# A change to a kernel

A Trainium2 kernel in raw Bass. Each change is traced through the code before it is run; then its result is given, and at the end why.

## The inputs

From the reference program:

~~~python
kernel_name = 'mk_prb_d1_jaxref_r8_9cd6d6'
~~~

The reference program's inputs, by name, type and shape:

~~~text
L0_attn_x: float32 [32, 256, 128]
L0_attn_W_x: float32 [256, 128]
L0_attn_b_x: float32 [256]
L0_attn_W_g: float32 [256, 128]
L0_attn_b_g: float32 [256]
L0_attn_conv_w: float32 [256, 1, 3]
L0_attn_conv_b: float32 [256]
L0_attn_A_raw: float32 [256, 16]
L0_attn_B_ssm: float32 [256, 16]
L0_attn_C_ssm: float32 [256, 16]
L0_attn_W_dt: float32 [256, 128]
L0_attn_b_dt: float32 [256]
L0_attn_W_out: float32 [128, 256]
L0_attn_b_out: float32 [128]
L0_attn_ln_g: float32 [128]
L0_attn_ln_b: float32 [128]
L0_ffn_W1: float32 [8, 128, 512]
L0_ffn_b1: float32 [8, 512]
L0_ffn_W2: float32 [8, 512, 128]
L0_ffn_b2: float32 [8, 128]
~~~

## The kernel

This version passes the check below. Parts that the changes do not touch are left out, as marked.

~~~python
from contextlib import ExitStack
import concourse.bass as bass
from concourse import mybir
ALU = mybir.AluOpType
ACT = mybir.ActivationFunctionType
AX_X = mybir.AxisListType.X
F32 = mybir.dt.float32
F32R = mybir.dt.float32r
BF16 = mybir.dt.bfloat16
I32 = mybir.dt.int32
U32 = mybir.dt.uint32
P = 128
Q = 32
NQ = P // Q
FT = 256
# ... lines 16 to 19 left out
def ssm_moe_layer(nc, x, W_x, b_x, W_g, b_g, conv_w, conv_b, A_raw, B_ssm, C_ssm, W_dt, b_dt,
                  W_out, b_out, ln_g, ln_b, W1, b1, W2, b2, out):
    B, L, D = x.shape
    H, S = A_raw.shape
    E, _, DFF = W1.shape
    assert D == P and H % P == 0 and DFF % P == 0 and L % P == 0
    NTOK = B * L
    NT = NTOK // P
# ... lines 28 to 31 left out
    CH = 512
    NCH = NTOK // CH
    TPC = CH // P
    NG = P // NQ
# ... lines 36 to 42 stand in the diff
    XT8 = NT // 8
    GB = 4
    NGATE = B // GB
    FH = FT // P
# ... lines 47 to 49 left out
    with ExitStack() as ctx:
        def sb(name, shape, dt=F32):
            return ctx.enter_context(nc.sbuf_tensor(name, shape, dt))
        def sem(name):
            return ctx.enter_context(nc.semaphore(name))
        xs_dram = nc.dram_tensor("sorted_tokens", [ROWS, D], F32).ap()
        ys_dram = nc.dram_tensor("sorted_outputs", [ROWS, D], F32).ap()
        xn_dram = nc.dram_tensor("normalised_tokens", [NTOK, D], F32).ap()
        RA = sb("RA", [P, NTOK])
        RB = sb("RB", [P, HB, NTOK])
        RC = sb("RC", [P, HB, NTOK])
        XN = RA[:, :].rearrange("p (t d) -> p t d", d=D)
        UT = [RA[:, :].rearrange("p (g c) -> p g c", g=NG), RC[:, 0, :].rearrange("p (g c) -> p g c", g=NG)]
        YT = [RC[:, 1, :], RA[:, :]]
        INTRA = RB[:, 0, 0:NTOK // 2].rearrange("p (g m) -> p g m", m=2 * Q)
        NGRP = HB * NG
        INJ = RB[:, 1, 0:NGRP * NQ * S].rearrange("p (g m) -> p g m", m=NQ * S)
        READ = RB[:, 1, NGRP * NQ * S:NGRP * NQ * S + NPAIR * P].rearrange("p (r m) -> p r m", m=P)
        RR = sb("RR", [P, 7 * CH], F32R)
        NSLOT = 4
# ... lines 70 to 83 stand in the diff
        eb = [AR[:, (4 + s) * CH:(5 + s) * CH] for s in range(2)]
        junk = AR[:, 6 * CH:7 * CH]
        W2S = [AR[:, s * DFF:(s + 1) * DFF].rearrange("p (k d) -> p k d", k=KB) for s in range(3)]
        RAWX = sb("RAWX", [P, DFF])
        W1RAW = [AR[:, 3 * CH:4 * CH], AR[:, 9 * CH:10 * CH], AR[:, 10 * CH:11 * CH], RAWX[:, :]]
        def raw_slot(k):
            return k + 1 if k < 2 else 0 if k % 2 == 0 else 3
# ... lines 91 to 98 stand in the diff
        VC = sb("VC", [P, 8 + E * KB])
        bx, bg, bdt, cb = (VC[:, 2 * n:2 * n + 2] for n in range(4))
# ... lines 101 to 104 left out
        WoT = sb("WoT", [P, HB, D])
        b2s = sb("b2s", [P, 3, D])
        b2p = sb("b2p", [P, D])
        lng = sb("lng", [P, D])
        lnb = sb("lnb", [P, D])
        bo = sb("bo", [P, D])
        bor = sb("bor", [P, D])
        bop = sb("bop", [P, D], BF16)
# ... lines 113 to 147 left out
        def carve(region, n, dt=F32):
# ... lines 149 to 171 left out
        EX = carve(RC1, NS2).rearrange("p (b s j) -> p b s j", b=HB, s=S)
        ER = carve(RC1, HB * S * Q).rearrange("p (b s j) -> p b s j", b=HB, s=S)
# ... lines 174 to 188 left out
        VV = [batch(RB[:, 1, o4:], k) for o4 in (0, 2 * TH, TH, 3 * TH) for k in range(2)]
        assert NB8 == 8 and NG * P == NTOK // 2 and NG * NQ * S == NTOK // 4 and PPB * P == NTOK // 4
        PS = ctx.enter_context(nc.psum_tensor("PS", [P, 8, 512], F32))
        ps = [PS[:, n, :] for n in range(8)]
# ... lines 193 to 214 left out
        s_step = sem("pool_steps")
        s_step2 = sem("sync_steps")
# ... lines 217 to 243 left out
        s_needr = sem("blocks_needed_in_a_row")
# ... lines 245 to 252 left out
        s_ue = [sem(f"u_stored_{hb}") for hb in range(HB)]
# ... lines 254 to 259 left out
        s_earg = sem("exponents_ready")
        s_eexp = sem("decays_ready")
# ... lines 262 to 267 left out
        s_xs = sem("sorted_tile_loaded")
        s_tt = sem("sorted_tile_transposed")
        s_xtr = sem("sorted_tile_in_place")
        s_xlo = sem("sorted_tile_low_ready")
        s_m1 = [sem(f"expert_{n}_hidden") for n in "ab"]
        s_re = [sem(f"expert_{n}_relu") for n in "ab"]
# ... lines 274 to 276 left out
        s_yst = sem("expert_output_stored")
# ... lines 278 to 290 left out
        s_fo = sem("output_ready")
        s_out = sem("output_stored")
# ... lines 293 to 299 stand in the diff
        XSR = ROWS // P
        NZ = -(-XSR // ZR)
        YR = (ROWS - NTOK) // P
        NY = -(-YR // ZR)
        small = [(vrows[0:2, :], b_x.rearrange("(b p) -> b p", p=P)), (vrows[2:4, :], b_g.rearrange("(b p) -> b p", p=P)),
# ... lines 305 to 309 left out
                 (Cssm[:, :, :], C_ssm.rearrange("(b p) s -> p b s", p=P)),
                 (lng[:, :], ln_g.rearrange("(o d) -> o d", o=1).broadcast_to([P, D])),
# ... lines 312 to 317 stand in the diff
            eng.wait_ge(s_bnd, 1)
            return [0, *nc.values_load_multi_w_load_instructions(tsi[0:1, :], engines=(eng.engine,), min_val=1, max_val=MAXT)[1]]
# ... lines 320 to 326 stand in the diff
                sp.dma_start(dst, src, allow_slow_non_contiguous=True).then_inc(s_small, 16)
            sp.wait_ge(s_zero, 1)
            for n in range(NZ):
                w = min(ZR, XSR - n * ZR) * D
                sp.dma_start(xs_z[:, n * ZR * D:n * ZR * D + w], ZERO[:, 0:w]).then_inc(s_fill, 16)
            for n in range(NY):
                w = min(ZR, YR - n * ZR) * D
                sp.dma_start(ys_dram[NTOK:ROWS, :].rearrange("(p r) d -> p (r d)", p=P)[:, n * ZR * D:n * ZR * D + w],
# ... lines 335 to 345 left out
            def load_w2(k):
                sp.dma_start(W2S[k % 3], W2[k % E].rearrange("(k p) d -> p k d", p=P)).then_inc(s_w2[k % 3], 16)
                sp.dma_start(b2s[:, k % 3, :], b2[k % E:k % E + 1, :].broadcast_to([P, D])).then_inc(s_w2[k % 3], 16)
            for c in range(6):
# ... lines 350 to 372 stand in the diff
            load_w1(2)
            load_w1(3)
            load_w2(2)
            for g in range(E):
                if 1 <= g < E - 1:
                    sp.wait_ge(s_m2, bounds[g])
                    load_w2(g + 2)
                if 1 <= g <= E - 3:
                    if g == 1:
                        sp.wait_ge(s_ws, 3)
                    else:
# ... lines 384 to 405 stand in the diff
                load_x(n)
            sp.wait_ge(s_yps, PPB)
            sp.wait_ge(s_xnd, 16 * NCH)
# ... lines 409 to 428 left out
        def _(pool):
# ... lines 430 to 434 left out
            nc.gpsimd.memset(identity[:, :], 0.0).then_inc(s_const, 1)
# ... lines 436 to 452 left out
            for q in range(QT):
                pool.wait_ge(s_nmr, q + 1)
                for t in range(PIECES[q], PIECES[q + 1] - NACT[q]):
                    ins = nc.gpsimd.tensor_scalar(XN[:, t, :], XN[:, t, :], mean[:, t:t + 1], rstd[:, t:t + 1],
                                                  ALU.subtract, ALU.mult)
                ins.then_inc(s_nrm, 1)
                if q == QT - 2:
                    pool.wait_ge(s_wr, 2)
                    pool.wait_ge(s_wh, 2)
                    nc.gpsimd.tensor_tensor(PW[:, 1, :, :].rearrange("p j m -> p (j m)"), WT,
                                            PW[:, 0, :, :].rearrange("p j m -> p (j m)").bitcast(F32), ALU.subtract).then_inc(s_wl, 1)
# ... lines 464 to 467 left out
            for t in range(NT + NSLOT):
                if t >= NSLOT:
                    pool.wait_ge(s_scat[t % NSLOT], 16 * (t // NSLOT))
                    pool.sem_inc(s_ready, 1)
                if t < NT:
                    nc.gpsimd.indirect_dma_start(out=xs_dram, in_=XN[:, t, :], in_offset=None,
                                                 out_offset=bass.IndirectOffsetOnAxis(ap=posi[:, t:t + 1], axis=0)
# ... lines 475 to 481 stand in the diff
                pool.wait_ge(s_w2[g % 3], 32 * (g // 3 + 1))
                pool.wait_ge(s_w2[(g + 1) % 3], 32 * ((g + 1) // 3 + 1))
                if g >= 1:
                    pool.wait_ge(s_yad, bounds[g])
                nc.gpsimd.tensor_tensor(b2p[:, :], b2s[:, g % 3, :], b2s[:, (g + 1) % 3, :], ALU.add).then_inc(s_b2, 1)
                pool.wait_ge(s_b2, 3 * g + 1)
                nc.gpsimd.tensor_scalar(b2p[:, :], b2p[:, :], 0.5, 0.0, ALU.mult, ALU.add).then_inc(s_b2, 1)
                pool.wait_ge(s_b2, 3 * g + 2)
                pool.wait_ge(s_small, 16 * NSMALL)
                nc.gpsimd.tensor_tensor(b2p[:, :], b2p[:, :], lnb[:, :], ALU.add).then_inc(s_b2, 1)
                pool.wait_ge(s_b2, 3 * g + 3)
                if 1 <= g < E - 1:
                    k = g + 2
                    pool.wait_ge(s_wph, k - 2)
                    nc.gpsimd.tensor_tensor(W1l[k % 3], W1RAW[raw_slot(k)], W1h[k % 3].bitcast(F32), ALU.subtract
                                            ).then_inc(s_wps, 1)
# ... lines 498 to 510 stand in the diff
                if n >= NAR:
                    pool.wait_ge(s_xb, n - NAR + 1)
                for t in range(TB8):
                    nc.gpsimd.indirect_dma_start(out=GA[n][:, t, :], out_offset=None, in_=ys_dram,
                                                 in_offset=bass.IndirectOffsetOnAxis(
# ... lines 516 to 523 left out
        def _(act):
            act.sem_inc(s_ysb, 1)
            nc.scalar.preload_act_table_set("natural_log_exp_and_others")
# ... lines 527 to 530 left out
            def quarter(q):
# ... lines 532 to 535 left out
                nc.scalar.activation(rstd[:, c], lt[5][:, c], ACT.Exp, scale=-0.5).then_inc(s_lny, 1)
            def high(s, i):
# ... lines 538 to 540 left out
                nc.scalar.activation(xh[s], ps[s], ACT.Copy, accum_out=sumx[:, bass.ds(i * 2 + s, 1)]).then_inc(s_hi[s], 1)
# ... lines 542 to 550 left out
            def weights():
                act.wait_ge(s_wt, 4 * HB)
                PWH = PW[:, 0, :, :].rearrange("p j m -> p (j m)")
                for b, n in ((0, 4 * P), (1, 2 * P)):
                    w = slice(b * 4 * P, b * 4 * P + n)
                    nc.scalar.activation(WT[:, w], ps[b][:, 0:n], ACT.Copy).then_inc(s_wr, 1)
                    nc.scalar.activation(PWH[:, w], ps[b][:, 0:n], ACT.Copy).then_inc(s_wh, 1)
                nc.scalar.activation(WoT[:, :, :].rearrange("p b d -> p (b d)"), ps[3][:, 2 * P:4 * P], ACT.Copy).then_inc(s_wo, 1)
            for q in range(QT):
                quarter(q)
                if q == QT - 1:
                    act.wait_ge(s_vt, 1)
                    nc.scalar.activation(VC[:, :], ps[2][:, 0:8 + E * KB], ACT.Copy).then_inc(s_vc, 1)
# ... lines 564 to 571 left out
            def softplus(c, blocks=range(HB)):
                for hb in blocks:
                    act.wait_ge(s_min[hb], c + 1)
                    nc.scalar.activation(eb[hb], mb[hb], ACT.Exp).then_inc(s_exp[hb], 1)
# ... lines 576 to 585 left out
            nc.scalar.activation(sv[:, :, :], sv[:, :, :], ACT.Exp).then_inc(s_asq, 1)
            act.wait_ge(s_asq, 1)
            nc.scalar.activation(sv[:, :, :], sv[:, :, :], ACT.Ln, bias=1.0).then_inc(s_asq, 1)
            bounds = expert_bounds(act)
            with act.Fori(1, NCH // 2 - 1) as i:
# ... lines 591 to 594 left out
            high(1, NCH // 2 - 1)
            gate_input(NCH - 3)
            softplus(NCH - 2)
            gate_input(NCH - 2)
            def high_weights(k):
                act.wait_ge(s_w1[raw_slot(k)], 16)
# ... lines 601 to 608 stand in the diff
            softplus(NCH - 1, [1])
            nc.scalar.preload_act_table_set("sigmoid_and_others")
            NPIECE = HB * NGATE
            RCF = RC[:, :, :].rearrange("p b t -> p (b t)")
            def gate_piece(n):
                z = RCF[:, bass.ds(n * (GB * L), GB * L)]
                nc.scalar.activation(z, z, ACT.Sigmoid, scale=-1.0).then_inc(s_sig, 1)
# ... lines 616 to 623 stand in the diff
            for g in range(E):
                if g == 2:
# ... lines 626 to 636 stand in the diff
                    act.wait_ge(s_w1[raw_slot(k)], 16 * raw_loads(k))
                    nc.scalar.activation(W1h[k % 3], W1RAW[raw_slot(k)], ACT.Copy).then_inc(s_wph, 1)
                with act.Fori(bounds[g], bounds[g + 1]) as i:
                    for n in range(2):
                        e = (g + n) % E
                        for k in range(KB):
                            if k % 2 == 0:
                                act.wait_ge(s_m1[n], i * KB + (k + 2))
                            nc.scalar.activation(HID[n][:, k, :], ps[2 * n + k // 2][:, (k % 2) * FT:(k % 2 + 1) * FT],
                                                 ACT.Relu, bias=B1C[:, e, k:k + 1]).then_inc(s_re[n], 1)
                    place_tile(i + 1)
# ... lines 648 to 660 stand in the diff
                for k in range(2):
                    r = 2 * q + k
                    nc.scalar.activation(D0[q % 2][:, k * BC:(k + 1) * BC], cmask[:, :], ACT.Identity,
                                         scale=A32[:, r:r + 1]).then_inc(s_d0, 1)
# ... lines 665 to 667 left out
            for r in range(NPAIR):
# ... lines 669 to 672 left out
                nc.scalar.activation(UT[hb][:, 2 * rp:2 * rp + 2, :],
                                     PS[:, 2 + 2 * (r % 3):4 + 2 * (r % 3), 0:BC], ACT.Copy).then_inc(s_yev, 1)
# ... lines 675 to 683 left out
            for g in range(NT // 4):
# ... lines 685 to 692 left out
                if g + 1 in CUT:
# ... lines 694 to 696 left out
                    nc.scalar.activation(f[2], f[0], ACT.Ln, scale=1.0 / D, bias=epst).then_inc(s_actl, 1)
                    act.wait_ge(s_actl, k + 1)
                    nc.scalar.activation(f[3], f[2], ACT.Exp, scale=-0.5).then_inc(s_fy, 1)
            scale_groups(NF - 1)
        @block.vector
        def _(dve):
# ... lines 703 to 731 left out
            def statistics(q):
# ... lines 733 to 747 left out
                V.scalar_tensor_tensor(lt[1][:, c], lt[3][:, c], 1.0 / D, lt[2][:, c], ALU.mult, ALU.add).then_inc(s_lnv, 1)
# ... lines 749 to 779 left out
            def low(s, i):
                dve.wait_ge(s_hi[s], i + 1)
                V.tensor_tensor(xl[s], ps[s], xh[s].bitcast(F32), ALU.subtract).then_inc(s_lo[s], 1)
# ... lines 783 to 790 left out
            V.tensor_tensor(PA, ps[6], PI, ALU.add).then_inc(s_rkd, 1)
# ... lines 792 to 796 left out
            link(V.scalar_tensor_tensor(pad, ts9[:, 0:E], float(FT), e9[:, 0:E], ALU.mult, ALU.subtract))
            PA3 = PA.rearrange("p (e t) -> p e t", e=E)
            link(V.tensor_tensor(PA3, pad.rearrange("p (e o) -> p e o", o=1).broadcast_to([P, E, NT]), PA3, ALU.add))
# ... lines 800 to 803 left out
            def clamp(c, hb):
                dve.wait_ge(s_pr[0][hb], c + 1)
                if not isinstance(c, int) or c:
                    dve.wait_ge(s_exp[hb], c)
                V.scalar_tensor_tensor(mb[hb], ps[2 + hb], bdt[:, hb:hb + 1], softc.broadcast_to([P, CH]), ALU.add, ALU.min,
                                       accum_out=acc2[:, hb, bass.ds(c, 1)]).then_inc(s_min[hb], 1)
            def split_low(k):
                dve.wait_ge(s_wsh, k + 1)
# ... lines 812 to 818 stand in the diff
                if not last and not (isinstance(c, int) and c == 0):
                    low(1 - s, i + s)
                if last:
                    dve.wait_ge(s_hi[0], NCH // 2)
                    dve.wait_ge(s_hi[1], NCH // 2)
# ... lines 824 to 827 left out
                if last:
                    dve.wait_ge(s_sumv, 1)
                    V.scalar_tensor_tensor(bdtm[:, :], bdt, float(NTOK), ps[1][:, 0:HB], ALU.mult, ALU.add
                                           ).then_inc(s_sumr, 1)
                for hb in range(HB):
                    dve.wait_ge(s_pr[1][hb], c + 1)
                    V.tensor_tensor(RB[:, hb, bass.ds(c * CH, CH)], ps[4 + hb], bx[:, hb:hb + 1].broadcast_to([P, CH]),
                                    ALU.add).then_inc(s_ue[hb], 1)
# ... lines 836 to 847 left out
            link(V.scalar_tensor_tensor(qf, pad, -1.0, tile256.broadcast_to([P, E]), ALU.mult, ALU.add))
# ... lines 849 to 854 left out
            link(V.scalar_tensor_tensor(cnt[:, 1:2], cnt[:, 0:1], blk[:, 1:2], ONE[:, 0:1], ALU.subtract, ALU.add))
            V.scalar_tensor_tensor(need[:, :], cnt[:, 1:2], 1.0, ONE[:, 0:1], ALU.max, ALU.mult).then_inc(s_need, 1)
# ... lines 857 to 865 stand in the diff
                dve.wait_ge(s_ln[hb], NCH)
                dve.wait_ge(s_ue[hb], NCH)
# ... lines 868 to 870 left out
            link(V.tensor_tensor(dtv[:, :, 1], bdtm[:, :], dtv[:, :, 1], ALU.subtract))
            link(V.tensor_tensor(dtv[:, :, 0], dtv[:, :, 0], dtv[:, :, 1], ALU.add))
            link(V.tensor_scalar(dtv[:, :, 0], dtv[:, :, 0], 1.0 / NTOK, DT_MIN, ALU.mult, ALU.max))
# ... lines 874 to 883 left out
            for hb in range(HB):
                for n in range(NGATE):
# ... lines 886 to 889 left out
                    link(V.tensor_scalar(TG, u, cwn[:, hb, 1:2], cbn[:, hb:hb + 1], ALU.mult, ALU.add))
                    link(V.scalar_tensor_tensor(t3[:, :, 1:L], u3[:, :, 0:L - 1], cwn[:, hb, 0:1], t3[:, :, 1:L],
# ... lines 892 to 900 stand in the diff
                        dve.wait_ge(s_xt[0], NCH // 2)
                        dve.wait_ge(s_xt[1], NCH // 2)
                    w = GB * NC
                    link(V.transpose(UT[hb][:, :, n * w:(n + 1) * w].rearrange("p g c -> p c g"),
# ... lines 905 to 910 stand in the diff
                V.tensor_tensor(EX[:, hb], av[:, hb].broadcast_to([P, S, Q + 1]),
                                jv[:, :].rearrange("p (o j) -> p o j", o=1).broadcast_to([P, S, Q + 1]), ALU.mult)
# ... lines 913 to 921 stand in the diff
            V.tensor_reduce(wmean[:, 0:HB], WoT[:, :, :], AX_X, ALU.add)
            link(V.tensor_reduce(wmean[:, HB:HB + 1], bo[:, :], AX_X, ALU.add))
            for b in range(HB):
                V.scalar_tensor_tensor(WoT[:, b, :], wmean[:, b:b + 1].broadcast_to([P, D]), -1.0 / D, WoT[:, b, :],
                                       ALU.mult, ALU.add)
            link(V.scalar_tensor_tensor(bo[:, :], wmean[:, HB:HB + 1].broadcast_to([P, D]), -1.0 / D, bo[:, :],
                                        ALU.mult, ALU.add))
            link(V.tensor_copy(bop[:, :], bo[:, :]))
            link(V.tensor_tensor(bor[:, :], bo[:, :], bop[:, :], ALU.subtract))
            V.tensor_copy(bop[Q:2 * Q, :], bor[Q:2 * Q, :])
            link(V.tensor_copy(bop[2 * Q:, :], bor[2 * Q:, :]))
            link(V.tensor_tensor(bor[2 * Q:, :], bor[2 * Q:, :], bop[2 * Q:, :], ALU.subtract))
# ... lines 934 to 939 stand in the diff
            link(V.reciprocal(sv2[:, :, :], sv2[:, :, :]))
            link(V.tensor_tensor(sv[:, :, :], sv[:, :, :], sv2[:, :, :], ALU.mult))
# ... lines 942 to 944 left out
            for hb in range(HB):
                ins = V.tensor_tensor(KT[:, hb], EX[:, hb, :, 0:Q].rearrange("p s j -> p j s"),
                                      sv2[:, hb, :].rearrange("p (o s) -> p o s", o=1).broadcast_to([P, Q, S]), ALU.mult)
            link(ins)
            for hb in range(HB):
                ins = V.tensor_reduce(KP[:, hb, Q - 1:2 * Q - 1], KT[:, hb], AX_X, ALU.add)
# ... lines 951 to 965 stand in the diff
            dve.wait_ge(s_eexp, 2)
            for hb in range(HB):
                ins = V.tensor_tensor(IE[:, hb], ER[:, hb],
                                      sv[:, hb, :].rearrange("p (s o) -> p s o", o=1).broadcast_to([P, S, Q]), ALU.mult)
            link(ins)
            link(V.transpose(TB[:, 0:HB * S * Q].rearrange("p (b g s) -> p b s g", b=HB, s=S), IE))
            INJ5 = INJ.rearrange("p (b g) (q s) -> p b g q s", b=HB, q=NQ)
            for q in range(NQ):
                r = slice(Q * q, Q * q + Q)
# ... lines 975 to 980 stand in the diff
                    V.tensor_tensor(RD[:, hb, 0:Q, rep * S:(rep + 1) * S],
                                    EX[:, hb, :, 1:Q + 1].rearrange("p s j -> p j s"),
# ... lines 983 to 992 stand in the diff
                    src = slice(Q * q, Q * (q + 1))
                    dst = slice(Q * (2 * (q // 2) + ab), Q * (2 * (q // 2) + ab + 1))
# ... lines 995 to 1002 stand in the diff
            ins.then_inc(s_mat, 1)
# ... lines 1004 to 1013 left out
            dve.wait_ge(s_m2, bounds[E])
            for q in range(NDUO):
                if q >= 2:
                    dve.wait_ge(s_yps, 2 * q - 2)
                dve.wait_ge(s_d0, 2 * q + 2)
                dve.wait_ge(s_inj, q + 1)
# ... lines 1020 to 1025 stand in the diff
            y_piece(1, 0)
            y_piece(1, 1)
            def scale_batch(k):
# ... lines 1029 to 1032 left out
                link(V.scalar_tensor_tensor(b_, sq, EPS * D, a, ALU.add, ALU.mult))
                link(V.scalar_tensor_tensor(a, b_, -0.5 / D, c15.broadcast_to([P, w]), ALU.mult, ALU.add))
# ... lines 1035 to 1044 left out
            def gain(n):
                w = 4 * len(by_scalar(n))
                dve.wait_ge(s_fn, scaled(by_scalar(n)[-1])[0])
                part = VV[n][:, 0:w, :]
# ... lines 1049 to 1095 left out
            for h in (1, 0):
                part = VV[n][:, 4 * h:4 * h + 4, :]
# ... lines 1098 to 1103 left out
                V.tensor_tensor(part, part, GA[n][:, 4 * h:4 * h + 4, :], ALU.add).then_inc(s_fo, 1)
        @block.tensor
        def _(pe):
            T = nc.tensor
            pe.wait_ge(s_const, 6)
            pe.wait_ge(s_wraw, 64)
            for n in range(4 * HB):
                bank = n // 4 if n < 3 * HB else 3
# ... lines 1112 to 1114 left out
                T.transpose(ps[bank][:, (n % 4) * P:(n % 4 + 1) * P], src, identity[:, :]).then_inc(s_wt, 1)
            pe.wait_ge(s_small, 16 * NSMALL)
            R = 8 + E * KB
            T.transpose(ps[2][:, 0:R], vrows[:, :], identity[0:R, 0:R]).then_inc(s_vt, 1)
            def transpose_chunk(s, i):
# ... lines 1120 to 1125 left out
                for t in range(TPC):
                    ins = T.transpose(ps[s][:, t * P:(t + 1) * P], XN[:, t0 + t, :], identity[:, :])
                ins.then_inc(s_xt[s], 1)
            pe.wait_ge(s_wh, 2)
            transpose_chunk(0, 0)
            transpose_chunk(1, 0)
# ... lines 1132 to 1142 stand in the diff
                for j in parts:
                    free = (s_min, s_ue, s_ge)[j]
                    for hb in range(HB):
                        if not isinstance(c, int) or c:
                            pe.wait_ge(free[hb], c)
                        n, bank = j * HB + hb, ps[2 + 2 * j + hb]
                        T.matmul(bank, PW[:, 0, n, :], xh[s], start=True, stop=False)
                        T.matmul(bank, PW[:, 0, n, :], xl[s], start=False, stop=False)
                        T.matmul(bank, PW[:, 1, n, :], xh[s], start=False, stop=True).then_inc(s_pr[j][hb], 1)
# ... lines 1152 to 1159 left out
            bounds = expert_bounds(pe)
            for i in range(1, NCH // 2 - 1):
                transpose_chunk(1, i)
                project(0, i)
                transpose_chunk(0, i + 1)
                project(1, i)
# ... lines 1166 to 1172 stand in the diff
                for v in range(2):
                    ins = T.matmul(ps[1][:, hb:hb + 1], PW[:, v, hb, :].bitcast(F32), sumt[:, :], start=(v == 0), stop=(v == 1))
            ins.then_inc(s_sumv, 1)
            project(1, i, [1, 2])
            for hb in range(HB):
                pe.wait_ge(s_min[hb], NCH)
            for g in range(E):
# ... lines 1180 to 1183 left out
                with pe.Fori(bounds[g], bounds[g + 1]) as i:
                    pe.wait_ge(s_xlo, i + 1)
                    for n in range(2):
                        slot = (g + n) % 3
# ... lines 1188 to 1191 left out
                        for k in range(KB):
                            bank = ps[2 * n + k // 2][:, (k % 2) * FT:(k % 2 + 1) * FT]
                            w = slice(k * P, (k + 1) * P)
# ... lines 1195 to 1203 stand in the diff
                    pe.wait_ge(s_ysb, i + 1)
                    for n in range(2):
                        slot = (g + n) % 3
                        if n == 1:
                            pe.wait_ge(s_w2[slot], 32 * ((g + 1) // 3 + 1))
                        for k in range(KB):
                            pe.wait_ge(s_re[n], i * KB + (k + 1))
                            for h in range(FH):
                                ins = T.matmul(ps[5 + h][:, 0:D], HID[n][:, k, h * P:(h + 1) * P], W2S[slot][:, k, :],
# ... lines 1213 to 1215 left out
            def inject(q):
# ... lines 1217 to 1219 left out
                for k in range(2):
                    for ab in range(2):
                        g = 4 * dp + 2 * k + ab
                        u = UT[hb][:, g, :].rearrange("p (b c) -> p b c", c=NC)[:, :, 0:NC - 1]
                        for w in range(2):
                            r0 = 64 * w + 32 * ab
                            dst = ps[q % 2][r0:r0 + 32, k * BC:(k + 1) * BC].rearrange(
                                "p (b c) -> p b c", c=NC)[:, :, 1:NC]
                            ins = T.matmul(dst, INJ[:, hb * NG + g, 32 * w:32 * w + 32], u, start=True, stop=True)
                ins.then_inc(s_inj, 1)
            def out_bank(r, w):
                return ps[2 + 2 * (r % 3) + w][:, 0:BC]
            inject(0)
            for q in range(NDUO):
# ... lines 1234 to 1236 left out
                for k in range(2):
                    r = 2 * q + k
# ... lines 1239 to 1245 stand in the diff
                        g = 4 * dp + 2 * k + ab
                        for w in range(2):
                            h = slice(64 * w, 64 * w + 64)
                            T.matmul(out_bank(r, w)[64 * ab:64 * ab + 64, :], INTRA[h, hb * NG + g, :], UT[hb][h, g, :],
                                     start=True, stop=False)
                pe.wait_ge(s_scan, q + 1)
                for k in range(2):
                    r = 2 * q + k
                    for w in range(2):
                        rows = slice(64 * w, 64 * w + 64)
                        ins = T.matmul(out_bank(r, w), READ[rows, r, :], SX[q % 2][rows, k * BC:(k + 1) * BC],
# ... lines 1257 to 1304 left out
~~~

## The check

Each version is built for the chip and then run in the instruction-level simulator with its race detector on. The run must end, and the outputs must be finite and agree with the reference within bounds. A version can fail by a data race, a semaphore race, a deadlock, NaN or inf, wrong values, a read of memory that it has not written, or a refusal by the build. The simulator fills memory that was never written with NaN and refuses most reads of bytes that still belong to an earlier tile.

## Change 1, to the kernel above

~~~diff
--- before.py
+++ after.py
@@ -36,7 +36,7 @@
     NPAIR = HB * NG // 2
     PPB = NG // 2
     MAXT = (NTOK + E * (FT - 1)) // FT
-    ROWS = (MAXT + 2) * FT
+    ROWS = (MAXT + 3) * FT
     PIECES = [0, NT // 8, NT // 2, NT]
     QT = len(PIECES) - 1
     NACT = [6, 12, 23]
@@ -70,14 +70,18 @@
         iot = sb("iot", [P, 2 + E])
         tile1, tile256, e64 = iot[:, 0:1], iot[:, 1:2], iot[:, 2:2 + E]
         need = sb("need", [P, 1], I32)
-        needr = sb("needr", [1, MAXT + 2], I32)
+        needr = sb("needr", [1, MAXT + 3], I32)
         xh = [RR[:, s * CH:(s + 1) * CH] for s in range(2)]
         xl = [RR[:, (2 + s) * CH:(3 + s) * CH] for s in range(2)]
         PW = RR[:, 4 * CH:4 * CH + 2 * 3 * HB * P].rearrange("p (v j m) -> p v j m", v=2, m=P)
         W1h = [RR[:, o * DFF:(o + 1) * DFF] for o in (0, 1, 4)]
         W1l = [RR[:, o * DFF:(o + 1) * DFF] for o in (2, 3, 5)]
         XT = sb("XT", [P, 2 * FT], F32R)
-        XTF = sb("XTF", [P, FT])
+        XTF = sb("XTF", [P, 2 * FT])
+        XSIN = sb("XSIN", [P, 2 * FT])
+        NTT = MAXT + 3
+        TEXP = 25
+        assert TEXP < NTOK // FT
         AR = sb("AR", [P, 11 * CH])
         ZERO = AR[:, 0:2 * CH]
         mb = [AR[:, (2 + s) * CH:(3 + s) * CH] for s in range(2)]
@@ -91,8 +95,7 @@
         def raw_loads(k):
             return sum(raw_slot(j) == raw_slot(k) for j in range(k + 1))
         HID = [AR[:, (4 + 2 * n) * CH:(6 + 2 * n) * CH].rearrange("p (k t) -> p k t", k=KB) for n in range(2)]
-        XSIN = AR[:, 8 * CH:8 * CH + FT].rearrange("p (h d) -> p h d", h=FH)
-        YSB = AR[:, 8 * CH + FT:9 * CH].rearrange("p (h d) -> p h d", h=FH)
+        YSB = AR[:, 8 * CH:9 * CH]
         TG = AR[:, 9 * CH:11 * CH]
         identity = sb("identity", [P, P])
         vrows = sb("vrows", [8 + E * KB, P])
@@ -293,7 +296,7 @@
         x_v = x.rearrange("b (s p) d -> p (b s) d", p=P)
         out_v = out.rearrange("b (s p) d -> p (b s) d", p=P)
         xn_v = xn_dram.rearrange("(t p) d -> p t d", p=P)
-        xs_v = xs_dram.rearrange("(t h p) d -> t p h d", h=FH, p=P)
+        xs_v = xs_dram.rearrange("(t k b) (q a) -> q t b k a", k=FT // Q, b=Q, q=NQ)
         ys_v = ys_dram.rearrange("(t h p) d -> t p h d", h=FH, p=P)
         xs_z = xs_dram.rearrange("(p r) d -> p (r d)", p=P)
         ZR = 2 * CH // D
@@ -312,6 +315,10 @@
                  (lnb[:, :], ln_b.rearrange("(o d) -> o d", o=1).broadcast_to([P, D])),
                  (bo[:, :], b_out.rearrange("(o d) -> o d", o=1).broadcast_to([P, D]))]
         NSMALL = len(small)
+        def slot(i):
+            return bass.ds((i & 1) * FT, FT)
+        def tile_of(region, i):
+            return region[:, slot(i)].rearrange("p (h d) -> p h d", h=FH)
         def gate_cols(n):
             return slice(n * GB * L, (n + 1) * GB * L)
         def expert_bounds(eng):
@@ -320,7 +327,7 @@
         block = ctx.enter_context(nc.Block())
         @block.sync
         def _(sp):
-            sp.sem_inc(s_yst, 16)
+            sp.sem_inc(s_yst, 32)
             for q in range(8):
                 sp.dma_start(XN[:, q * XT8:(q + 1) * XT8, :], x_v[:, q * XT8:(q + 1) * XT8, :]).then_inc(s_x[q], 16)
             for dst, src in small:
@@ -350,23 +357,31 @@
                 store_xn(c)
             bounds = expert_bounds(sp)
             sp.wait_ge(s_need, 1)
-            sp.dma_start(needr[:, :], need[0:MAXT + 2, 0:1], allow_slow_non_contiguous=True).then_inc(s_needr, 16)
+            sp.dma_start(needr[:, :], need[0:MAXT + 3, 0:1], allow_slow_non_contiguous=True).then_inc(s_needr, 16)
             for c in range(6, 12):
                 store_xn(c)
             sp.wait_ge(s_needr, 16)
             def wait_rows(i):
                 sp.wait_ge(s_ready, sp.value_load(needr[0:1, i], min_val=1, max_val=NT))
+            def load_tile(t):
+                for q in range(NQ):
+                    part = xs_v[q][t] if isinstance(t, int) else xs_v[q][bass.ds(t, 1)].rearrange("o b k a -> b (o k) a")
+                    sp.dma_start(XSIN[Q * q:Q * q + Q, slot(t)].rearrange("p (k a) -> p k a", a=Q), part).then_inc(s_xs, 16)
             wait_rows(slice(0, 1))
-            sp.dma_start(XSIN, xs_v[0]).then_inc(s_xs, 16)
+            load_tile(0)
             sp.wait_ge(s_fill, 16 * NZ)
             sp.wait_ge(s_fily, 16 * NY)
             for s in range(2):
                 load_w2(s)
+            wait_rows(slice(1, 2))
+            sp.wait_ge(s_xs, 16 * NQ)
+            load_tile(1)
             for c in range(12, NCH):
                 store_xn(c)
             sp.wait_ge(s_tt, 1)
-            wait_rows(slice(1, 2))
-            sp.dma_start(XSIN, xs_v[1]).then_inc(s_xs, 16)
+            wait_rows(slice(2, 3))
+            sp.wait_ge(s_xs, 2 * 16 * NQ)
+            load_tile(2)
             for hb in range(HB):
                 sp.wait_ge(s_exp[hb], NCH)
                 sp.wait_ge(s_min[hb], NCH)
@@ -384,22 +399,29 @@
                         sp.wait_ge(s_wps, g - 1)
                     load_w1(g + 3)
                 with sp.Fori(bounds[g], bounds[g + 1]) as i:
+                    sp.wait_ge(s_xs, i * (16 * NQ) + 3 * 16 * NQ)
+                    sp.sem_inc(s_step2, 1)
                     sp.wait_ge(s_tt, i + 2)
-                    wait_rows(bass.ds(i + 2, 1))
-                    sp.dma_start(XSIN, xs_v[bass.ds(i + 2, 1)].rearrange("o p h d -> p (o h) d")).then_inc(s_xs, 16)
+                    sp.sem_inc(s_step2, 1)
+                    wait_rows(bass.ds(i + 3, 1))
+                    sp.sem_inc(s_step2, 1)
+                    load_tile(i + 3)
                     sp.wait_ge(s_yad, i + 1)
-                    sp.dma_start(ys_v[bass.ds(i, 1)].rearrange("o p h d -> p (o h) d"), YSB).then_inc(s_yst, 16)
+                    sp.sem_inc(s_step2, 1)
+                    sp.wait_ge(s_yst, i * 16 + 32)
+                    sp.sem_inc(s_step2, 1)
+                    sp.dma_start(ys_v[bass.ds(i, 1)].rearrange("o p h d -> p (o h) d"), tile_of(YSB, i)).then_inc(s_yst, 16)
             def load_x(n):
                 sp.dma_start(XB[n] if n in PLAIN else GA[n], x_v[:, n * TB8:(n + 1) * TB8, :]).then_inc(s_xg[n], 16)
             def load_xn(n):
                 sp.dma_start(VV[n], xn_v[:, n * TB8:(n + 1) * TB8, :]).then_inc(s_xr[n], 16)
+            sp.wait_ge(s_xs, bounds[E] * (16 * NQ) + 3 * 16 * NQ)
+            sp.sem_inc(s_step2, 1)
+            sp.wait_ge(s_tt, bounds[E] + 3)
+            sp.sem_inc(s_xs, 16 * NQ * (NTT - NTOK // FT - 3))
             sp.wait_ge(s_m2, bounds[E])
             sp.sem_inc(s_step2, 1)
-            sp.wait_ge(s_yst, bounds[E] * 16 + 16)
-            sp.sem_inc(s_step2, 1)
-            sp.wait_ge(s_xs, bounds[E] * 16 + 32)
-            sp.sem_inc(s_step2, 1)
-            sp.wait_ge(s_tt, bounds[E] + 1)
+            sp.wait_ge(s_yst, bounds[E] * 16 + 32)
             sp.sem_inc(s_step2, 1)
             sp.wait_ge(s_mat, 1)
             for n in range(NPL):
@@ -475,7 +497,7 @@
                                                  ).then_inc(s_scat[t % NSLOT], 16)
             def low_part(i):
                 pool.wait_ge(s_xtr, i + 1)
-                nc.gpsimd.tensor_tensor(XT[:, FT:2 * FT], XTF[:, :], XT[:, 0:FT].bitcast(F32), ALU.subtract
+                nc.gpsimd.tensor_tensor(XT[:, FT:2 * FT], XTF[:, slot(i)], XT[:, 0:FT].bitcast(F32), ALU.subtract
                                         ).then_inc(s_xlo, 1)
             bounds = expert_bounds(pool)
             for g in range(E):
@@ -498,13 +520,13 @@
                 with pool.Fori(bounds[g], bounds[g + 1]) as i:
                     low_part(i + 1)
                     pool.wait_ge(s_ysb, i + 2)
-                    nc.gpsimd.tensor_tensor(YSB, YSB, b2p[:, :].rearrange("p (o d) -> p o d", o=1).broadcast_to([P, FH, D]),
+                    nc.gpsimd.tensor_tensor(tile_of(YSB, i), tile_of(YSB, i), b2p[:, :].rearrange("p (o d) -> p o d", o=1).broadcast_to([P, FH, D]),
                                             ALU.add).then_inc(s_yad, 1)
             pool.wait_ge(s_m2, bounds[E])
             pool.sem_inc(s_step, 1)
-            pool.wait_ge(s_xs, bounds[E] * 16 + 32)
-            pool.sem_inc(s_step, 1)
-            pool.wait_ge(s_yst, bounds[E] * 16 + 16)
+            pool.wait_ge(s_tt, bounds[E] + 3)
+            pool.sem_inc(s_xlo, NTT - NTOK // FT)
+            pool.wait_ge(s_yst, bounds[E] * 16 + 32)
             pool.sem_inc(s_step, 1)
             pool.wait_ge(s_mat, 1)
             for n in range(NB8):
@@ -601,8 +623,7 @@
                 nc.scalar.activation(W1h[k], W1RAW[raw_slot(k)], ACT.Copy).then_inc(s_wsh, 1)
             high_weights(0)
             act.wait_ge(s_tt, 1)
-            nc.scalar.activation(XTF[:, :], ps[0][:, 0:FT], ACT.Copy)
-            nc.scalar.activation(XT[:, 0:FT], ps[0][:, 0:FT], ACT.Copy).then_inc(s_xtr, 1)
+            nc.scalar.activation(XT[:, 0:FT], XTF[:, 0:FT], ACT.Copy).then_inc(s_xtr, 1)
             softplus(NCH - 1, [0])
             gate_input(NCH - 1)
             high_weights(1)
@@ -616,8 +637,7 @@
             def place_tile(i):
                 act.wait_ge(s_tt, i + 1)
                 act.wait_ge(s_xlo, i)
-                nc.scalar.activation(XTF[:, :], ps[4][:, 0:FT], ACT.Copy)
-                nc.scalar.activation(XT[:, 0:FT], ps[4][:, 0:FT], ACT.Copy).then_inc(s_xtr, 1)
+                nc.scalar.activation(XT[:, 0:FT], XTF[:, slot(i)], ACT.Copy).then_inc(s_xtr, 1)
             for hb in range(HB):
                 act.wait_ge(s_ge[hb], NCH)
                 act.wait_ge(s_ln[hb], NCH)
@@ -626,11 +646,6 @@
                     with act.If(bounds[2] < NPIECE):
                         with act.Fori(bounds[2], NPIECE) as n:
                             gate_piece(n)
-                    nc.scalar.preload_act_table_set("natural_log_exp_and_others")
-                    act.wait_ge(s_earg, 1)
-                    nc.scalar.activation(EX, EX, ACT.Exp).then_inc(s_eexp, 1)
-                if g == 3:
-                    nc.scalar.activation(ER, ER, ACT.Exp).then_inc(s_eexp, 1)
                 if 1 <= g < E - 1:
                     k = g + 2
                     act.wait_ge(s_m2, bounds[g])
@@ -648,13 +663,16 @@
                     if g < 2:
                         with act.If(i < NPIECE):
                             gate_piece(nc.s_assert_within(i, 0, NPIECE - 1, skip_runtime_bounds_check_because="the If"))
+                    with act.If(i == TEXP):
+                        nc.scalar.preload_act_table_set("natural_log_exp_and_others")
+                        act.wait_ge(s_earg, 1)
+                        nc.scalar.activation(EX, EX, ACT.Exp).then_inc(s_eexp, 1)
+                        nc.scalar.activation(ER, ER, ACT.Exp).then_inc(s_eexp, 1)
                     act.wait_ge(s_m2, i + 1)
                     act.wait_ge(s_yst, i * 16 + 16)
                     for h in range(FH):
-                        ins = nc.scalar.activation(YSB[:, h, :], ps[5 + h][:, 0:D], ACT.Copy, scale=0.5)
+                        ins = nc.scalar.activation(YSB[:, bass.ds((i & 1) * FT + h * D, D)], ps[5 + h][:, 0:D], ACT.Copy, scale=0.5)
                     ins.then_inc(s_ysb, 1)
-            act.wait_ge(s_xlo, bounds[E] + 1)
-            act.sem_inc(s_xtr, 1)
             def decay(q):
                 if q >= 2:
                     act.wait_ge(s_scan, q - 1)
@@ -812,7 +830,17 @@
                 V.tensor_tensor(W1l[k % 3], W1RAW[raw_slot(k)], W1h[k % 3].bitcast(F32), ALU.subtract).then_inc(s_ws, 1)
             def low_tile(i):
                 dve.wait_ge(s_xtr, i + 1)
-                V.tensor_tensor(XT[:, FT:2 * FT], XTF[:, :], XT[:, 0:FT].bitcast(F32), ALU.subtract).then_inc(s_xlo, 1)
+                V.tensor_tensor(XT[:, FT:2 * FT], XTF[:, slot(i)], XT[:, 0:FT].bitcast(F32), ALU.subtract
+                                ).then_inc(s_xlo, 1)
+            done = [0]
+            def tiles_to(n):
+                for i in range(done[0], min(n, NTT)):
+                    dve.wait_ge(s_xs, 16 * NQ * (i + 1))
+                    if i >= 2:
+                        dve.wait_ge(s_xlo, i - 1)
+                    V.transpose(XTF[:, slot(i)].rearrange("p (k b) -> p k b", b=Q),
+                                XSIN[:, slot(i)].rearrange("p (k a) -> p k a", a=Q)).then_inc(s_tt, 1)
+                    done[0] = i + 1
             def step(s, i, last=False):
                 c = i * 2 + s
                 clamp(c, 0)
@@ -857,9 +885,11 @@
             with dve.Fori(1, NCH // 2 - 1) as i:
                 step(0, i)
                 step(1, i)
+            tiles_to(1)
             step(0, NCH // 2 - 1)
             step(1, NCH // 2 - 1, last=True)
             split_low(1)
+            tiles_to(3)
             bounds = expert_bounds(dve)
             for hb in range(HB):
                 dve.wait_ge(s_min[hb], NCH)
@@ -892,9 +922,12 @@
                                                 ALU.mult, ALU.add))
                     link(V.scalar_tensor_tensor(t3[:, :, 0:L - 1], u3[:, :, 1:L], cwn[:, hb, 2:3], t3[:, :, 0:L - 1],
                                                 ALU.mult, ALU.add))
+                    due = 4 * (hb * NGATE + n)
+                    tiles_to(3 + (22 * (due + 2)) // 64)
                     dve.wait_ge(s_sig, hb * NGATE + n + 1)
                     link(V.tensor_tensor(TG, TG, z, ALU.mult))
                     link(V.tensor_tensor(z, u, TG, ALU.subtract))
+                    tiles_to(3 + (22 * (due + 3)) // 64)
                     if hb == 0 and n == 0:
                         dve.wait_ge(s_ready, NT)
                         dve.wait_ge(s_xnd, 16 * NCH)
@@ -905,6 +938,7 @@
                                      z.rearrange("p (c i) -> p c i", i=Q)))
                     if hb == 0 and n == 0:
                         split_weights(2)
+                    tiles_to(3 + (22 * (due + 4)) // 64)
             dve.wait_ge(s_jv, 2)
             av = aval[:, :, :].rearrange("p b (s o) -> p b s o", o=1)
             for hb in range(HB):
@@ -913,9 +947,12 @@
                 ins = V.tensor_tensor(ER[:, hb], av[:, hb].broadcast_to([P, S, Q]),
                                       jr[:, :].rearrange("p (o j) -> p o j", o=1).broadcast_to([P, S, Q]), ALU.mult)
             ins.then_inc(s_earg, 1)
+            tiles_to(26)
             for n in range(3 * NTOK // 2 // CH):
                 hb, c = (0, n * CH) if n < NCH // 2 else (1, n * CH - NTOK // 2)
                 V.memset(RB[:, hb, c:c + CH], 0.0)
+                if n in (11, 23):
+                    tiles_to(27 + n // 12)
             V.memset(KP.rearrange("p b j -> p (b j)"), 0.0)
             dve.wait_ge(s_const, 6)
             dve.wait_ge(s_wo, 1)
@@ -934,6 +971,7 @@
             link(V.tensor_copy(bop[2 * Q:, :], bor[2 * Q:, :]))
             link(V.tensor_reduce(half4[:, :, :], identity[:, :].rearrange("p (q h s) -> p h q s", q=NQ, h=2), AX_X, ALU.add))
             link(V.tensor_reduce(half[:, :], half4[:, :, :], AX_X, ALU.add))
+            tiles_to(29)
             dve.wait_ge(s_eexp, 1)
             V.tensor_scalar(sv[:, :, :], EX[:, :, :, 1], -1.0, None, ALU.add)
             link(V.tensor_scalar(sv2[:, :, :], Aneg[:, :, :], 1e-6, None, ALU.add))
@@ -951,15 +989,19 @@
             link(ins)
             TO = TA[:, 0:HB * Q * Q].rearrange("p (b i j) -> p b i j", b=HB, j=Q)
             TT = TB[:, 0:HB * Q * Q].rearrange("p (b g i) -> p b g i", b=HB, i=Q)
+            tiles_to(30)
             for j in range(Q):
                 ins = V.tensor_copy(TO[:, :, :, j], KP[:, :, Q - 1 - j:2 * Q - 1 - j])
             link(ins)
+            tiles_to(31)
             link(V.transpose(TB[:, 0:HB * Q * Q].rearrange("p (b g i) -> p b i g", b=HB, i=Q), TO))
             IN5 = INTRA.rearrange("p (b g) (w i) -> p b g w i", b=HB, i=Q)
             for q in range(NQ):
                 r = slice(Q * q, Q * q + Q)
                 for hb in range(HB):
                     ins = V.tensor_copy(IN5[r, hb, :, q % 2, :], TT[r, hb])
+                if q % 2:
+                    tiles_to(32 + q // 2)
             link(ins)
             IE = TA[:, 0:HB * S * Q].rearrange("p (b s j) -> p b s j", b=HB, s=S)
             IT = TB[:, 0:HB * S * Q].rearrange("p (b g s) -> p b g s", b=HB, s=S)
@@ -975,6 +1017,7 @@
                 for hb in range(HB):
                     ins = V.tensor_copy(INJ5[r, hb, :, q, :], IT[r, hb])
             link(ins)
+            tiles_to(34)
             RD = TA.rearrange("p (b i x) -> p b i x", b=HB, x=Q)
             for hb in range(HB):
                 for rep in range(Q // S):
@@ -983,10 +1026,12 @@
                                     Cssm[:, hb, :].rearrange("p (o s) -> p o s", o=1).broadcast_to([P, Q, S]), ALU.mult)
                     ins = V.tensor_copy(RD[:, hb, Q, rep * S:(rep + 1) * S], EX[:, hb, :, Q])
             link(ins)
+            tiles_to(35)
             for hb in range(HB):
                 ins = V.transpose(TB.rearrange("p (b g i) -> p b i g", b=HB, i=Q + 1)[:, hb],
                                   RD[:, hb])
             link(ins)
+            tiles_to(36)
             RT = TB.rearrange("p (r a i) -> p a r i", a=2, i=Q + 1)
             for ab in range(2):
                 for q in range(NQ):
@@ -995,8 +1040,11 @@
                     m = Q * (2 * ab + q % 2)
                     V.tensor_scalar(READ[dst, :, m:m + Q], RT[src, ab, :, 0:Q], half[src, q % 2:q % 2 + 1], None, ALU.mult)
                     ins = V.tensor_scalar(AP2[dst, q % 2, :], RT[src, ab, :, Q], half[src, q % 2:q % 2 + 1], None, ALU.mult)
+                if ab == 0:
+                    tiles_to(37)
             link(ins)
             link(V.tensor_tensor(A32[:, :], AP2[:, 0, :], AP2[:, 1, :], ALU.add))
+            tiles_to(MAXT + 1)
             dve.wait_ge(s_re[0], bounds[E] * KB)
             for n in range(2):
                 ins = V.memset(ps[n][:, :].rearrange("p (b c) -> p b c", c=NC)[:, :, 0], 0.0)
@@ -1020,6 +1068,8 @@
                 V.tensor_tensor_scan(SX[q % 2], D0[q % 2], ps[q % 2], 0.0, ALU.mult, ALU.add).then_inc(s_scan, 1)
                 if q >= DPB:
                     y_piece(0, q - DPB)
+                if q == 2:
+                    tiles_to(NTT)
                 if q in (DPB - 2, DPB + 2, DPB + 5):
                     add_x((q - DPB + 2) // 3)
             dve.wait_ge(s_ytr, NYP)
@@ -1132,11 +1182,6 @@
             pe.wait_ge(s_oh, 1)
             T.matmul(ps[6], NUL, OH, start=True, stop=True).then_inc(s_rank, 1)
             T.matmul(ps[7], ONEB, OH, start=True, stop=True).then_inc(s_rank, 1)
-            def transpose_tile(i, bank):
-                pe.wait_ge(s_xs, i * 16 + 16)
-                for h in range(FH):
-                    ins = T.transpose(ps[bank][:, h * P:(h + 1) * P], XSIN[:, h, :], identity[:, :])
-                ins.then_inc(s_tt, 1)
             def project(s, i, parts=range(3)):
                 c = i * 2 + s
                 pe.wait_ge(s_lo[s], i + 1)
@@ -1166,7 +1211,6 @@
             i = NCH // 2 - 1
             transpose_chunk(1, i)
             project(0, i)
-            transpose_tile(0, 0)
             project(1, i, [0])
             pe.wait_ge(s_sumx, 1)
             for hb in range(HB):
@@ -1195,9 +1239,6 @@
                             T.matmul(bank, W1h[slot][:, w], XT[:, 0:FT], start=True, stop=False)
                             T.matmul(bank, W1h[slot][:, w], XT[:, FT:2 * FT], start=False, stop=False)
                             T.matmul(bank, W1l[slot][:, w], XT[:, 0:FT], start=False, stop=True).then_inc(s_m1[n], 1)
-                    if g == 0:
-                        pe.wait_ge(s_ue[0], NCH)
-                    transpose_tile(i + 1, 4)
                     if g == 0:
                         pe.wait_ge(s_ue[1], NCH)
                         pe.wait_ge(s_ge[0], NCH)
@@ -1239,7 +1280,6 @@
                     if r >= 3:
                         pe.wait_ge(s_yev, r - 2)
                     if r == 1:
-                        pe.wait_ge(s_xtr, bounds[E] + 1)
                         pe.wait_ge(s_ysb, bounds[E] + 1)
                         pe.sem_inc(s_step3, 1)
                     for ab in range(2):
~~~

### Trace

**Step 1. Hunks in order.**
- Shapes: ROWS and needr grow by one tile; XTF doubles; XSIN becomes its own [P, 512]; YSB takes all of AR[8CH:9CH]; NTT and TEXP are new.
- xs_v becomes a 32-block view; slot and tile_of pick a half by i & 1.
- sp: s_yst starts at 32, load_tile makes four DMAs, two tiles are prefetched deeper, and the tail adds to s_xs.
- pool: slotted low_part and bias add, new tail, s_xlo bump.
- act: reads XTF instead of ps[0]/ps[4]; both Exps move under If(i == TEXP); the final s_xtr increment goes.
- dve: tiles_to transposes XSIN to XTF at many points.
- pe: transpose_tile and the waits on s_ue[0] and s_xtr go.

**Step 2. Sizes.** `NG * P == NTOK // 2` with NG = 32 gives NTOK = 8192, NT = 64, NCH = 16. `tiles_to(3 + (22 * (due + 4)) // 64)` fits NPIECE = 16. If E = 8, MAXT = 39 and NTT = 42. Let T = bounds[E], from 32 to 39. Loads cover tiles 0..T+2, at most tile 41, whose last row is 10751, inside ROWS = 10752. needr index i+3 reaches 41 of 42. In bounds.

**Step 3. Does the view give the same transposed tile?** Source row t*256+k*32+b, column 32q+a lands at XSIN[32q+b, k*32+a]. The vector skill page says the DVE transposes independent 32×32 blocks, so XTF[32q+a, k*32+b] receives it. Partition is the feature and column the token within the tile, as the PE transpose gave. All F32, SBUF to SBUF, legal.

**Step 4. Can a partial s_xs count pass a wait?** Four DMAs share s_xs, 64 per tile, and the DMA page warns about DMAs in flight on one semaphore. sp waits 64 before tile 1, 128 before tile 2, and `i * (16 * NQ) + 3 * 16 * NQ` before tile i+3. Only one tile is in flight, so each 64-boundary means that all four DMAs landed.

**Step 5. XSIN reuse.** Tile 2 overwrites slot 0 after s_tt ≥ 1. Tile i+3 overwrites the slot of tile i+1 after s_tt ≥ i+2: i=0 tile 3 after tile 1; i=25 tile 28 after tile 26; i=T-1 tile T+2 after tile T. Ordered.

**Step 6. XTF and XT reuse.** dve tile i waits s_xlo ≥ i-1, so low parts 0..i-2 are finished; each followed act's read through s_xtr. act overwrites XT for tile i+1 after s_m1 of both experts reached i*4+4, so PE has finished its reads; `act.wait_ge(s_xlo, i)` covers the earlier low read. PE reads only after s_xlo ≥ i+1. Closed.

**Step 7. YSB and s_yst.** The start is 32. act i=0 and i=1 need 16 and 32, met at once; i=2 needs 48, so store 0 has landed. sp waits i*16+32 before store i, so all earlier stores are complete and no two overlap. The tail waits 16T+32, all T stores. Pool adds the bias on the same slot between s_ysb ≥ i+2 and s_yad. Nothing overlaps.

**Step 8. Early dve waits.** tiles_to(1) needs tile 0, which hangs on scatters and need; need is computed before the Fori. tiles_to(3) makes tile 2 wait for s_xlo ≥ 1, which low_tile(0) on dve itself supplies. Its call is in lines left out. The one printed span between the last step and tiles_to(3) holds only split_low(1), so the call must lie inside step or earlier; a call after tiles_to(3) would hang. That place cannot be settled from the printed lines.

**Step 9. Gate section, first trip.** due=0: tiles_to(3), then s_sig ≥ 1. act piece 0 follows place_tile(1), needing s_tt ≥ 2. Next 3+66//64 gives tiles_to(4) before split_weights(2). Does tile 3 need expert 2's weights? It needs s_xlo ≥ 2, from iteration 0; bounds[1] ≥ 1 keeps that in g=0, and sp's `s_ws, 3` wait is only at g=1. No cycle. Piece 15: 3+(22*62)//64 = 24 tiles before s_sig 16, while act needs 17. Fine.

**Step 10. TEXP.** At i=25 act first runs place_tile(26), needing s_tt ≥ 27. dve has 25 tiles before s_earg, then 26, 27, 28 and 29 before `dve.wait_ge(s_eexp, 1)`. Tile 28 needs s_xlo ≥ 27, supplied by pool's low_part(26) in iteration 25, before act's YSB write. So s_earg comes first and dve never waits for s_eexp with act short of a tile. TEXP < 32 ≤ T, so the If fires exactly once. Gates end by i=15 or at g==2 when bounds[2] < 16, so Sigmoid precedes the table switch; the ScalarE page says cheap functions such as Relu and copy are in every set.

**Step 11. Tail counts.** T=32: sp and pool wait s_tt ≥ 35. Tile 34 needs s_xs 2240 and s_xlo 33 = T+1, both reached. Then s_xs gains 64*7, reaching 64*42, and s_xlo becomes 43, while dve needs at most 40. Both bumps stand before the s_mat waits, so dve's tiles_to(36..40), ahead of s_mat, are fed. T=39: s_tt ≥ 42 comes only at q == 2. The loops need only s_tt ≥ 40, given by tiles_to(MAXT + 1); scans 0..2 need s_d0 and s_inj from act and pe, past their loops. No cycle shows. Excess tiles transpose stale but written XSIN into XTF, read by nobody.

**Step 12. Are the bumps ordered?** Each follows s_tt ≥ T+3, so dve's waits on the real counts have passed. PE's and act's s_xlo waits are at most T. No ambiguous meeting.

**Step 13. Removed PE waits.** ps[4] loses the s_ue[0] wait. Its next writer is out_bank(1, 0). `pe.wait_ge(s_ue[1], NCH)` remains in g=0, and dve signals s_ue[0] before s_ue[1] in its FIFO. The s_xtr wait protected act's ps[4] read, which is gone. No bank conflict.

**Step 14. New links on dve.** tiles_to sits between `ins` and `link(ins)` in the INTRA and READ loops; it touches only XSIN and XTF, and link still names the earlier instruction.

**Step 15. Space.** Printed tensors after the change: RA/RB/RC 163840, RR 14336, AR 22528, XT 2048, XTF 2048, XSIN 2048, RAWX 2048, WoT to bop 5376, identity 512, vrows 512, VC 160, iot and needr about 210: about 215670 bytes. The SBUF page gives about 208 KiB (212992) usable under a 16 KiB scratch, 229376 active. Before the change the same list was about 212590, leaving some 400 bytes for everything in lines 113 to 147. Long-lived posi alone is 256, with Cssm, A32, AP2, mean and rstd besides. Either nearly all are carved, or the actual ceiling is above 208 KiB. The second looks likelier, but the refusal stays open.

**Step 16. Weighing.** No race, lost wait or wrong index was found. The riskiest new access is dve's write of XTF slot i&1, closed by `dve.wait_ge(s_xlo, i - 1)`. Two doubts remain: a build refusal for space, met first if real, then the unseen low_tile(0) call. The forecast is a pass.

Verdict before the run: it passes the check (chance of passing: 73 in 100).

### Result

The version passed the check.

## Why change 1 passed

A near version failed with a semaphore race:

~~~text
SemaphoreRace: DVE (I-3644) waits for semaphore $202 sorted_tile_loaded >= 64, which can be met by SP (I-201) (incremented it to 16), SP (I-202) (incremented it to 32), SP (I-203) (incremented it to 48), SP (I-204) (incremented it to 64) and also by SP (I-221) (incremented it to 80), SP (I-222) (incremented it to 96), SP (I-223) (incremented it to 112), SP (I-224) (incremented it to 128): on hardware the wait may pass after either.
~~~

From that version to this one (the hunks that bear on the fault; 6 others are left out):

~~~diff
--- before.py
+++ after.py
@@ -375,4 +375,5 @@
                 load_w2(s)
             wait_rows(slice(1, 2))
+            sp.wait_ge(s_xs, 16 * NQ)
             load_tile(1)
             for c in range(12, NCH):
@@ -380,4 +381,5 @@
             sp.wait_ge(s_tt, 1)
             wait_rows(slice(2, 3))
+            sp.wait_ge(s_xs, 2 * 16 * NQ)
             load_tile(2)
             for hb in range(HB):
@@ -398,8 +400,15 @@
                     load_w1(g + 3)
                 with sp.Fori(bounds[g], bounds[g + 1]) as i:
+                    sp.wait_ge(s_xs, i * (16 * NQ) + 3 * 16 * NQ)
+                    sp.sem_inc(s_step2, 1)
                     sp.wait_ge(s_tt, i + 2)
+                    sp.sem_inc(s_step2, 1)
                     wait_rows(bass.ds(i + 3, 1))
+                    sp.sem_inc(s_step2, 1)
                     load_tile(i + 3)
                     sp.wait_ge(s_yad, i + 1)
+                    sp.sem_inc(s_step2, 1)
+                    sp.wait_ge(s_yst, i * 16 + 32)
+                    sp.sem_inc(s_step2, 1)
                     sp.dma_start(ys_v[bass.ds(i, 1)].rearrange("o p h d -> p (o h) d"), tile_of(YSB, i)).then_inc(s_yst, 16)
             def load_x(n):
~~~

The easiest place to break is `s_xs`. Each tile is now four DMAs that add 16 each, and a second slot lets a later tile be issued before DVE has waited for the earlier one. The DMA skill page gives the rule: DMAs in flight on one semaphore can fill each other's count, and only the full increment shows that data has landed.

In the near version `load_tile(1)` followed `wait_rows(slice(1, 2))` with nothing that waited for tile 0. Its message shows the effect: DVE (I-3644) waits for 64, which I-201 to I-204 can meet, and so can I-221 to I-224, likely the four parts of tile 1.

This version puts `sp.wait_ge(s_xs, 16 * NQ)` before tile 1, `sp.wait_ge(s_xs, 2 * 16 * NQ)` before tile 2, and `sp.wait_ge(s_xs, i * (16 * NQ) + 3 * 16 * NQ)` before tile i+3. One tile at a time is in flight, so each multiple of 64 has one meaning. The message names only DVE's wait for 64, which the first of these three makes safe; that the other two were needed follows from the same rule and was not run separately. Before the change, one DMA per tile was gated by `s_tt`, which the consumer raised only after its own `s_xs` wait.

Slot reuse is kept by `sp.wait_ge(s_tt, i + 2)` and `dve.wait_ge(s_xlo, i - 1)`.

On a chip. No chip run of this version is shown, and a pass in the simulator leaves that open.

The trace in hindsight. The forecast was right. Two details in the steps are false, and neither bears on the result. Step 1 says that two tiles are prefetched deeper, but the prefetch is one tile deeper: the loop's load went from tile i+2 to tile i+3. Step 14 holds for the INTRA loop only: in the READ loop `tiles_to(37)` runs after the `ab == 0` pass, and `link(ins)` names an instruction of the `ab == 1` pass, issued after it.

Step 4 decided it: waits of 64, 128 and i*64+192 leave one tile in flight, which is what the near version lacked. Steps 5, 6 and 7 close the slots, and steps 11 and 12 the tail counts: 2240 + 448 = 2688 = 64*42.

Step 8 rested on the left-out call of `low_tile(0)`; the pass settles that it comes early enough. Step 14 rested on the left-out body of `link`. Step 15's sum recounts to 215668 bytes, above 212992, and the build accepted it, so that doubt is settled. Step 2 took E = 8 as an assumption.

To carry over. When a change splits a load into several DMAs on one semaphore and prefetches a further tile, check that the issuer waits for the full count of the earlier tile, or for a signal that the consumer raises after its own wait for that count, before it issues the next.
